# A change to a kernel

A Trainium2 kernel in raw Bass for eight cores. Each change is traced through the code before it is run; then its result is given, and at the end why.

## The inputs

From the reference program:

~~~python
kernel_name = 'mk_seq_preln_d1_jaxref_1024_325dd4'
def setup_inputs(seed: int = 0):
    np.random.seed(seed)
    _w = jnp.asarray
    def _L0_attn_setup():
        import jax, jax.numpy as jnp
        import numpy as np
        DIM = 1024
        HEADS = 16
        GROUPS = 4
        DIM_HEAD = 64
        INNER = HEADS * DIM_HEAD
        KV_DIM = 2 * DIM_HEAD * GROUPS
        B, N = (4, 2048)
        EPS = 1e-06
        def _layernorm(x, scale, bias, eps=EPS):
            mu = jnp.mean(x, axis=-1, keepdims=True)
            var = jnp.mean(jnp.square(x - mu), axis=-1, keepdims=True)
            return (x - mu) * jax.lax.rsqrt(var + eps) * scale + bias
        key = jax.random.key(seed)
        ks = jax.random.split(key, 10)
        lecun = lambda k, shape: jax.random.normal(k, shape, jnp.float32) * (1.0 / np.sqrt(shape[0]))
        return {'x': jax.random.normal(ks[0], (B, N, DIM), jnp.float32), 'ln_scale': jnp.ones((DIM,), jnp.float32), 'ln_bias': jnp.zeros((DIM,), jnp.float32), 'Wq': lecun(ks[1], (DIM, INNER)), 'Wkv': lecun(ks[2], (DIM, KV_DIM)), 'qn_scale': jnp.ones((DIM_HEAD,), jnp.float32), 'qn_bias': jnp.zeros((DIM_HEAD,), jnp.float32), 'kn_scale': jnp.ones((DIM_HEAD,), jnp.float32), 'kn_bias': jnp.zeros((DIM_HEAD,), jnp.float32), 'Wout': lecun(ks[3], (INNER, DIM))}
    _L0_attn_in = _L0_attn_setup()
    def _L0_ffn_setup():
        import jax, jax.numpy as jnp
        import numpy as np
        EMBED_DIM = 1024
        HIDDEN = 4 * EMBED_DIM
        BATCH, SEQ = (4, 4096)
        EPS = 1e-05
        def _quant_weight(w):
            s = jnp.clip(jnp.mean(jnp.abs(w)), EPS, None)
            wq = jnp.clip(jnp.round(w / s), -1.0, 1.0) * s
            return w + jax.lax.stop_gradient(wq - w)
        def _quant_act(x):
            scale = 127.0 / jnp.clip(jnp.max(jnp.abs(x), axis=-1, keepdims=True), EPS, None)
            xq = jnp.clip(jnp.round(x * scale), -128.0, 127.0) / scale
            return x + jax.lax.stop_gradient(xq - x)
        def _bitlinear(x, w):
            return jnp.einsum('bsi,oi->bso', _quant_act(x), _quant_weight(w))
        key = jax.random.key(seed)
        k1, k2, k3 = jax.random.split(key, 3)
        x = jax.random.normal(k1, (BATCH, SEQ, EMBED_DIM), dtype=jnp.float32)
        w1 = jax.random.normal(k2, (HIDDEN, EMBED_DIM), dtype=jnp.float32) * (1.0 / np.sqrt(EMBED_DIM))
        w2 = jax.random.normal(k3, (EMBED_DIM, HIDDEN), dtype=jnp.float32) * (1.0 / np.sqrt(HIDDEN))
        return {'x': x, 'w1': w1, 'w2': w2}
    _L0_ffn_in = _L0_ffn_setup()
    _d = {
        "L0_attn_x": _L0_attn_in["x"],
        "L0_attn_ln_scale": _L0_attn_in["ln_scale"],
        "L0_attn_ln_bias": _L0_attn_in["ln_bias"],
        "L0_attn_Wq": _L0_attn_in["Wq"],
        "L0_attn_Wkv": _L0_attn_in["Wkv"],
        "L0_attn_qn_scale": _L0_attn_in["qn_scale"],
        "L0_attn_qn_bias": _L0_attn_in["qn_bias"],
        "L0_attn_kn_scale": _L0_attn_in["kn_scale"],
        "L0_attn_kn_bias": _L0_attn_in["kn_bias"],
        "L0_attn_Wout": _L0_attn_in["Wout"],
        "L0_ffn_w1": _L0_ffn_in["w1"],
        "L0_ffn_w2": _L0_ffn_in["w2"],
    }
    _x0 = _d["L0_attn_x"]
    _d["L0_attn_x"] = jax.random.normal(jax.random.fold_in(jax.random.key(seed), 1), (16, 2048, 1024), dtype=_x0.dtype)
    del _x0
    return _d
~~~

## The kernel

This version passes the check below. Parts that the changes do not touch are left out, as marked.

~~~python
import numpy as np
import ml_dtypes
from contextlib import ExitStack
import concourse.bass as bass
import concourse.mybir as mybir
from concourse.bass_utils import run_bass_kernel_spmd
from concourse.alu_op_type import AluOpType as OP
F32 = mybir.dt.float32
BF16 = mybir.dt.bfloat16
F16 = mybir.dt.float16
F8 = mybir.dt.float8e4
AF = mybir.ActivationFunctionType
AX = mybir.AxisListType
NSEQ, N, D, NH, NG, DH, HID = 2, 2048, 1024, 16, 4, 64, 4096
NT = NSEQ * N // 128
NB = NSEQ * N // 512
RND = 1536.0
TABLES = "natural_log_exp_and_others"
SLOTS = {"SG": 6, "SH": 4, "LK": 8, "LX": 4, "LAO": 2, "OUT": 4}
DMA = ("CONST", "SG", "SH", "LK", "LX", "LAO", "AOS", "OUT", "SPL", "LXT", "WRO", "WRQ", "WQS", "WOS")
PE_JOBS = ("XT", "KV", "KT", "Q", "QT", "AT", "WO", "YT", "F1", "HT", "F2", "WS")
class Plan:
    def __init__(self):
        self.order = {e: [] for e in ("pe", "act", "dve", "pool", "sp")}
        self.count = {}
        self.value = {}
        self.bank = {}
        self.due = []
        self.now = 0
    def put(self, engine, kind, *ix):
        name = kind + (str(ix[-1] % SLOTS[kind]) if kind in SLOTS else "")
        self.count[name] = self.count.get(name, 0) + 1
        self.value[(kind, *ix)] = (name, self.count[name] * (16 if kind in DMA else 1))
        self.order[engine].append((kind, *ix))
        if kind in PE_JOBS:
            self.bank[(kind, *ix)] = len(self.bank)
    def at(self, delay, engine, kind, *ix):
        self.due.append((self.now + delay, engine, kind, *ix))
    def flush(self, until=None):
        left = []
        for k, (when, *job) in enumerate(self.due):
            if until is not None and tuple(until) in self.value:
                left = left + self.due[k:]
                break
            if when <= self.now or until is not None:
                self.put(*job)
            else:
                left.append((when, *job))
        self.due = left
    def need(self, *job):
        if job not in self.value:
            self.flush(until=job)
        assert job in self.value, job
def make_plan():
    pl = Plan()
    put, at = pl.put, pl.at
    def x_in(b):
        for T in range(4 * b, 4 * b + 4):
            put("sp", "LK", T)
            put("dve", "BN", T)
        put("act", "RX", b)
    def x_norm(b):
        for T in range(4 * b, 4 * b + 4):
            put("dve", "XN", T)
    def xt(b, j):
        put("pe", "XT", b, j)
        put("act" if b < 4 else "dve", "XTE", b, j)
        if j == 3 and b > 0:
            put("sp", "SPL", b)
    def kv(T):
        put("pe", "KV", T)
        put("act", "KVE", T)
        put("dve", "KSQ", T)
        put("dve", "KRD", T)
        if T % 4 == 3:
            put("act", "RK", T // 4)
            for t in range(T - 3, T + 1):
                put("dve", "KN", t)
    def kt(b):
        put("pe", "KT", b)
        put("dve", "KTE", b)
    def q(T, h):
        if T >= 2:
            pl.need("QN", T - 2)
        put("pe", "Q", T, h)
        put("dve", "QE", T, h)
        if h == 1:
            put("pool", "QSQ", T)
            at(1, "dve", "QRD", T)
            at(1, "act", "RQ", T)
            at(2, "dve", "QN", T)
    def qt(T):
        pl.need("QN", T)
        put("pe", "QT", T)
        put("dve", "QTE", T)
    def lao(T):
        put("sp", "LAO", T)
    def at_(T):
        put("pe", "AT", T)
        put("dve", "ATE", T)
    def wo(T, h):
        pl.need("LX", T)
        if T and h == 0:
            pl.need("YQ", T - 1)
        put("pe", "WO", T, h)
        put("dve", "WOE", T, h)
        if h == 1:
            put("dve", "BN3", T)
            at(1, "act", "R3", T)
            at(1, "dve", "YQ", T)
    def yt(T):
        pl.need("YQ", T)
        put("pe", "YT", T)
        put("dve", "YTE", T)
    def f1(T, n):
        if T and n == 0:
            pl.need("HQ", T - 1)
        put("pe", "F1", T, n)
        put("dve", "F1E", T, n)
        if n == 7:
            at(1, "act", "GEL", T)
            at(2, "dve", "HQ", T)
    def ht(T, j):
        pl.need("HQ", T)
        put("pe", "HT", T, j)
        put("dve", "HTE", T, j)
    def f2(T, h, k):
        if k == 0:
            put("pe", "F2", T, h)
        else:
            pl.order["pe"].append(("F2+", T, h, k))
        if k == 3:
            put("dve", "F2E", T, h)
            if h == 1:
                put("sp", "OUT", T)
                if T + 4 < NT:
                    at(1, "sp", "LX", T + 4)
    def F1(T):
        return [(2.0, f1, T, n) for n in range(8)]
    def F2(T):
        return [(2.0, f2, T, h, k) for h in (0, 1) for k in range(4)]
    def HT(T):
        return [(0.6, ht, T, j) for j in range(4)]
    def Q(T):
        return [(2.0, q, T, h) for h in (0, 1)]
    def WO(T):
        return [(2.0, wo, T, h) for h in (0, 1)]
    def sg_user(i):
        if i < 2:
            return ("dve", "WKC", i)
        if i < 6:
            return ("pool", "WQC", i - 2)
        if i < 10:
            return ("act", "WOC", i - 6)
        if i < 42:
            return ("act" if i % 2 else "dve", "WA" if i % 2 else "WD", (i - 10) // 16, (i - 10) % 16)
        return ("dve", "WT", 0, i - 42)
    def weights(i):
        if i < 58:
            job = sg_user(i)
            if job[1] == "WQC":
                put("dve", "WQM", job[2])
            put(*job)
            if job[1] == "WQC" and job[2] == 3:
                put("sp", "WQS", 0)
            if job[1] == "WOC" and job[2] == 3:
                put("sp", "WOS", 0)
            if i in (25, 41):
                put("pe", "WS", job[2])
                put("dve", "WSE", job[2])
            if i + 6 < 58:
                put("sp", "SG", i + 6)
            if i >= 54:
                put("sp", "SH", i - 54)
        else:
            r = i - 58
            put("dve", "WT", 1, r)
            if r + 4 < 16:
                put("sp", "SH", r + 4)
# ... lines 180 to 200 left out
        for T in range(4 * b, 4 * b + 4):
            kv(T)
        weights(2 + b)
        kt(b)
    for T in range(4):
        for h in (0, 1):
            q(T, h)
        if T > 1:
            qt(T - 2)
        for i in range(3):
            weights(6 + 3 * T + i)
    qt(2)
    qt(3)
    x_in(4)
    stream = 18
    tail = []
    for p in range(NB + 2):
        jobs = []
        if p == 0:
            for b in range(4, 8):
                jobs += [(0.0, x_norm, b)]
                if b < 7:
                    jobs += [(0.0, x_in, b + 1)]
                jobs += [(0.6, xt, b, j) for j in range(4)]
                jobs += [(2.0, kv, T) for T in range(4 * b, 4 * b + 4)]
                jobs += [(0.6, kt, b)]
        A = 4 * (p + 1)
        if p < 2:
            jobs += [(0.0, put, "sp", "LXT", p + 1)]
            jobs += Q(A) + Q(A + 1) + [(0.6, qt, A)] + Q(A + 2) + [(0.6, qt, A + 1)] + Q(A + 3)
            jobs += [(0.6, qt, A + 2), (0.6, qt, A + 3)]
            if p == 1:
                jobs += [(0.0, put, "sp", "WRO", 2), (0.0, lao, 0), (0.0, lao, 1)]
                jobs += [(0.0, put, "sp", "LX", t) for t in range(4)]
        else:
            T = 4 * (p - 2)
            jobs += tail[:4] + [(0.6, at_, T), (0.0, lao, T + 2)] + WO(T) + [(0.6, at_, T + 1), (0.0, lao, T + 3)]
            jobs += [(0.6, yt, T)] + WO(T + 1) + F1(T) + tail[4:] + [(0.6, at_, T + 2)]
            jobs += [(0.6, yt, T + 1)] + WO(T + 2) + F1(T + 1) + HT(T) + F2(T) + [(0.6, at_, T + 3)]
            jobs += [(0.6, yt, T + 2)] + WO(T + 3)
            if p < NB - 1:
                jobs += [(0.0, put, "sp", "WRQ", p), (0.0, put, "sp", "LXT", p + 1)]
            jobs += F1(T + 2) + HT(T + 1) + F2(T + 1) + [(0.6, yt, T + 3)]
            if p < NB - 1:
                jobs += Q(A) + Q(A + 1) + Q(A + 2) + [(0.6, qt, A)] + Q(A + 3) + [(0.6, qt, A + 1)]
                jobs += [(0.0, put, "sp", "WRO", p + 1)]
            jobs += F1(T + 3) + HT(T + 2) + F2(T + 2)
            if p < NB - 1:
                jobs += [(0.6, qt, A + 2), (0.6, qt, A + 3)]
            if p <= NB:
                jobs += [(0.0, lao, T + 4), (0.0, lao, T + 5)]
            jobs += HT(T + 3)
            tail = F2(T + 3)
            if p == NB + 1:
                jobs += tail
        total = sum(j[0] for j in jobs)
        pos, spent, granted = 0, 0.0, 0.0
        bonus = 5.0
        base = (total - (4 * bonus if 1 < p < NB else 0)) / 64
        for k in range(64):
            pl.now += 1
            gelu = any(d[2] == "GEL" and d[0] <= pl.now for d in pl.due)
            pl.flush()
            if p < 2 and k % 2 == 0 and stream < 74:
                weights(stream)
                stream += 1
            granted += base + (bonus if gelu and 1 < p < NB else 0.0)
            mid = (spent + granted) / 2
            last = k == 63
            if p < NB:
                i = 128 * p + 2 * k
                for kt2 in (i, i + 1):
                    put("pe", "S", kt2)
                    put("act", "EXP", kt2)
            while pos < len(jobs) and spent + jobs[pos][0] / 2 < mid:
                cost, fn, *args = jobs[pos]
                fn(*args)
                spent += cost
                pos += 1
            if p < NB or (p == NB and k == 0):
                for kt2 in (128 * p + 2 * k - 2, 128 * p + 2 * k - 1):
                    if kt2 >= 0:
                        put("pe", "PV", kt2)
                        if kt2 % 16 == 15:
                            put("dve", "NRM", kt2 // 16)
                        if kt2 % 128 == 127:
                            put("sp", "AOS", kt2 // 128)
            while pos < len(jobs) and (last or spent + jobs[pos][0] / 2 < granted):
                cost, fn, *args = jobs[pos]
                fn(*args)
                spent += cost
                pos += 1
        assert pos == len(jobs)
    pl.now += 9
    pl.flush()
    return pl
class Queue:
    def __init__(self, q, plan, sems):
        self.q, self.plan, self.sems, self.passed = q, plan, sems, {}
    def wait_ge(self, *job):
        name, value = self.plan.value[job]
        if self.passed.get(name, 0) < value:
            self.q.wait_ge(self.sems[name], value)
            self.passed[name] = value
def build_program(detect_races=True):
# ... lines 306 to 309 left out
    x_in = nc.dram_tensor("x", [NSEQ * N, D], F32, kind="ExternalInput").ap()
    wq_in = nc.dram_tensor("wq", [D, D], F32, kind="ExternalInput").ap()
    wkv_in = nc.dram_tensor("wkv", [D, 512], F32, kind="ExternalInput").ap()
    wout_in = nc.dram_tensor("wout", [D, D], F32, kind="ExternalInput").ap()
    w1t_in = nc.dram_tensor("w1t", [D, HID], F32, kind="ExternalInput").ap()
    w2t_in = nc.dram_tensor("w2t", [HID, D], F32, kind="ExternalInput").ap()
    ln2_in = nc.dram_tensor("ln2", [128, 16], F32, kind="ExternalInput").ap()
    qkn_in = nc.dram_tensor("qkn", [128, 4], F32, kind="ExternalInput").ap()
    qkr_in = nc.dram_tensor("qkr", [128, 256], F32, kind="ExternalInput").ap()
    idb_in = nc.dram_tensor("idb", [128, 128], BF16, kind="ExternalInput").ap()
    idh_in = nc.dram_tensor("idh", [128, 128], F16, kind="ExternalInput").ap()
    ones_in = nc.dram_tensor("ones", [128, 128], F32, kind="ExternalInput").ap()
    y_out = nc.dram_tensor("y", [NSEQ * N, D], F32, kind="ExternalOutput").ap()
    scr_x = nc.dram_tensor("scr_x", [NB, 128, 4096], BF16).ap()
    scr_ao = nc.dram_tensor("scr_ao", [NB, 128, 4096], BF16).ap()
    scr_wq = nc.dram_tensor("scr_wq", [128, 8192], BF16).ap()
    scr_wo = nc.dram_tensor("scr_wo", [128, 8192], BF16).ap()
    def sb(name, width, dt):
        return es.enter_context(nc.sbuf_tensor(name, [128, width], dt))[:]
    W1f = sb("W1", 8 * HID, F8)
    W1 = W1f.rearrange("p (c w) -> p c w", w=HID)
    WOB = W1f.bitcast(BF16)[:, 8192:16384]
    W2f = sb("W2", 32 * D, F8)
    W2 = W2f.rearrange("p (c w) -> p c w", w=D)
    WR = sb("WR", 8192, BF16)
    WRc = WR.rearrange("p (c w) -> p c w", w=D)
    K = sb("K", 2 * 2 * N, BF16).rearrange("p (s g n) -> p s g n", s=2, g=2)
    V = sb("V", 2 * 4 * 16 * 65, BF16).rearrange("p (s g k d) -> p s g k d", s=2, g=4, k=16)
    QB = [sb(f"QB{i}", 4096, BF16) for i in range(2)]
    QBc = [a.rearrange("p (c w) -> p c w", w=512) for a in QB]
    WKV = QBc[1]
    P = sb("P", 4 * 1024, BF16).rearrange("p (k w) -> p k w", w=1024)
    AOf = sb("AO", 4 * 1024, BF16)
    AO = AOf.rearrange("p (t w) -> p t w", w=1024)
    XS = sb("XS", 2 * 1024, F32).rearrange("p (k w) -> p k w", w=1024)
    XSb = XS.rearrange("p k w -> p (k w)").bitcast(BF16)
    AOL = XSb[:, 0:2048].rearrange("p (k w) -> p k w", w=1024)
    AOT = XSb[:, 2048:4096].rearrange("p (k c w) -> p k c w", k=2, c=8)
    XQ = sb("XQ", 1024, F32)
    X2 = sb("X2", 4 * 1024, F32).rearrange("p (k w) -> p k w", w=1024)
    XC = sb("XC", 1024, F32)
    YB = sb("YB", 1024, F32)
    YQ = YB.bitcast(F16)[:, 0:1024]
    YT = YB.bitcast(BF16)[:, 1024:2048].rearrange("p (c w) -> p c w", w=128)
    KR = YB.rearrange("p (k w) -> p k w", w=256)
    KS = XC.rearrange("p (k w) -> p k w", w=256)
    H = sb("H", HID, F32)
    HQ = sb("HQ", HID, F16)
    XN = HQ.bitcast(BF16).rearrange("p (t w) -> p t w", w=1024)
    HT = sb("HT", HID, BF16)
    HTc = HT.rearrange("p (c w) -> p c w", w=128)
    HTx = HT.rearrange("p (c w) -> p c w", w=512)
    SG = [W2f.bitcast(F32)[:, 2048 * k:2048 * k + 2048] for k in range(4)] + \
        [H[:, 2048 * k:2048 * k + 2048] for k in range(2)]
    SH = [SG[4], SG[5], HQ.bitcast(F32), HT.bitcast(F32)]
    XK = [X2[:, k] for k in range(4)] + [W1f.bitcast(F32)[:, 1024 * k:1024 * k + 1024] for k in range(4)]
    QH = sb("QH", 2 * 1024, BF16).rearrange("p (k w) -> p k w", w=1024)
    KH = QH[:, 0].rearrange("p (t w) -> p t w", w=256)
# ... lines 368 to 374 left out
    def col(name, width):
        cols[name] = sb("s_" + name, width, F32)
        return cols[name]
    cst = col("cst", 3)
    gtmp = AOf.bitcast(F32)[:, 256:512]
# ... lines 380 to 382 left out
    bs3 = col("bs3", 12)
    mvx = col("mvx", 2 * NT)
    rx = col("rx", NT)
    wsum = col("wsum", 32)
    wmean = col("wmean", 16)
# ... lines 388 to 393 left out
    den = col("den", 16)
    mv3 = col("mv3", 2 * NT)
    r3 = col("r3", NT)
    am3 = col("am3", NT)
    c1 = col("c1", NT)
    c2 = col("c2", NT)
    tmp = col("tmp", 8)
    PS = es.enter_context(nc.psum_tensor("PS", [128, 2 * 1024], F32))[:].rearrange("p (k w) -> p k w", w=1024)
    PV = es.enter_context(nc.psum_tensor("PV", [128, 1024], F32))[:]
    PA = es.enter_context(nc.psum_tensor("PA", [128, 1024], F32))[:]
    PVr = PV.rearrange("p (r w) -> p r w", w=512)
    def bank(dt, *job):
        k = pl.bank[job] % 2
        return PA[:, 512 * k:512 * k + 512] if dt == F32 else \
            PA.bitcast(dt)[:, 1024 * k:1024 * k + 1024]
    CONSUMER = {"XT": "XTE", "KV": "KVE", "KT": "KTE", "Q": "QE", "QT": "QTE", "AT": "ATE", "WO": "WOE",
                "YT": "YTE", "F1": "F1E", "HT": "HTE", "F2": "F2E", "WS": "WSE"}
    by_bank = {n: job for job, n in pl.bank.items()}
    sems = {name: es.enter_context(nc.semaphore("m_" + name)) for name in pl.count}
    vseq = es.enter_context(nc.semaphore("vseq"))
    aseq = es.enter_context(nc.semaphore("aseq"))
    blk = es.enter_context(nc.Block())
    @blk.sync
    def _(q):
        sp = Queue(q, pl, sems)
        for kind, *ix in pl.order["sp"]:
            if kind == "CONST":
                for dst, src in ((idb, idb_in), (idh, idh_in), (ones, ones_in), (ln2, ln2_in),
                                 (qkn, qkn_in), (qkr, qkr_in)):
                    q.dma_start(out=dst, in_=src).then_inc(sems["CONST"], 16)
            elif kind == "SG":
                i, = ix
                slot = SG[i % 6]
                if 6 <= i < 8:
                    sp.wait_ge("WKC", i - 6)
                elif 8 <= i < 12:
                    sp.wait_ge("WQC", i - 8)
                elif 12 <= i < 16:
                    sp.wait_ge("WOC", i - 12)
                elif 16 <= i < 48:
                    sp.wait_ge("WA" if i % 2 else "WD", (i - 16) // 16, (i - 16) % 16)
                elif i >= 48:
                    sp.wait_ge("WT", 0, i - 48)
# ... lines 437 to 440 left out
                elif i < 10 or 26 <= i < 42:
                    w_in, r = (wq_in, i - 2) if i < 6 else (wout_in, i - 6) if i < 10 else (w2t_in, i - 26)
                    q.dma_start(out=slot.rearrange("p (c w) -> p c w", w=1024),
                                in_=w_in[256 * r:256 * r + 256].rearrange("(c p) w -> p c w", p=128)
                                ).then_inc(sems[f"SG{i % 6}"], 16)
                else:
                    r = (i - 10) % 16
                    q.dma_start(out=slot, in_=w1t_in[128 * (r // 2):128 * (r // 2) + 128,
                                                     2048 * (r % 2):2048 * (r % 2) + 2048]
                                ).then_inc(sems[f"SG{i % 6}"], 16)
            elif kind == "SH":
# ... lines 452 to 456 left out
                elif r == 2:
                    sp.wait_ge("XT", 7, 3)
                else:
                    sp.wait_ge("SPL", 7)
                    sp.wait_ge("KV", 31)
# ... lines 462 to 464 left out
            elif kind == "LK":
                T, = ix
                if T >= 8:
                    sp.wait_ge("XN", T - 8)
                q.dma_start(out=XK[T % 8], in_=x_in[128 * T:128 * T + 128]).then_inc(sems[f"LK{T % 8}"], 16)
            elif kind == "LX":
                T, = ix
                if T >= 4:
                    sp.wait_ge("OUT", T - 4)
                else:
                    sp.wait_ge("XN", 31)
                q.dma_start(out=X2[:, T % 4], in_=x_in[128 * T:128 * T + 128]).then_inc(sems[f"LX{T % 4}"], 16)
            elif kind == "AOS":
                p, = ix
                sp.wait_ge("NRM", 8 * p + 7)
                q.dma_start(out=scr_ao[p], in_=AOf).then_inc(sems["AOS"], 16)
            elif kind == "LAO":
                T, = ix
                sp.wait_ge("AOS", T // 4)
                sp.wait_ge("QN", min(4 * (T // 4) + 11, NT - 1))
                if T >= 2:
                    sp.wait_ge("AT", T - 2)
                q.dma_start(out=AOL[:, T % 2], in_=scr_ao[T // 4, :, 1024 * (T % 4):1024 * (T % 4) + 1024]
                            ).then_inc(sems[f"LAO{T % 2}"], 16)
            elif kind == "SPL":
                b, = ix
                sp.wait_ge("XTE", b, 3)
                q.dma_start(out=scr_x[b], in_=HT).then_inc(sems["SPL"], 16)
            elif kind == "LXT":
                b, = ix
                sp.wait_ge("SPL", b)
                if b == 1:
                    sp.wait_ge("KV", 31)
                else:
                    sp.wait_ge("S", 128 * (b - 1) - 1)
                q.dma_start(out=QB[b % 2], in_=scr_x[b]).then_inc(sems["LXT"], 16)
            elif kind == "WQS":
                sp.wait_ge("WQC", 3)
                q.dma_start(out=scr_wq, in_=WR).then_inc(sems["WQS"], 16)
            elif kind == "WOS":
                sp.wait_ge("WOC", 3)
                q.dma_start(out=scr_wo, in_=WOB).then_inc(sems["WOS"], 16)
            elif kind == "WRO":
                p, = ix
                sp.wait_ge("WOS", 0)
                sp.wait_ge("WQS", 0)
                sp.wait_ge("Q", 4 * p + 3, 1)
                q.dma_start(out=WR, in_=scr_wo).then_inc(sems["WRO"], 16)
            elif kind == "WRQ":
                p, = ix
                sp.wait_ge("WO", 4 * p - 5, 1)
                q.dma_start(out=WR, in_=scr_wq).then_inc(sems["WRQ"], 16)
            elif kind == "OUT":
                T, = ix
                sp.wait_ge("F2E", T, 1)
                q.dma_start(out=y_out[128 * T:128 * T + 128], in_=X2[:, T % 4]).then_inc(sems[f"OUT{T % 4}"], 16)
        for T in range(NT - 4, NT):
            sp.wait_ge("OUT", T)
    @blk.tensor
    def _(q):
        pe = Queue(q, pl, sems)
        def free(kind, *ix):
            n = pl.bank[(kind, *ix)]
            if n >= 2:
                was, *wix = by_bank[n - 2]
                pe.wait_ge(CONSUMER[was], *wix)
        q.wait_ge(sems["CONST"], 96)
        for kind, *ix in pl.order["pe"]:
# ... lines 533 to 546 left out
            elif kind == "PV":
# ... lines 548 to 553 left out
                pe.wait_ge("ONES", 0)
                if kt == 0 and u:
                    pe.wait_ge("NRM", u - 1)
                for r in (0, 1):
                    for t in range(4):
                        ins = q.matmul(out=PVr[:, r, 65 * t:65 * t + 65],
                                       lhsT=P[:, i % 4, 512 * r + 128 * t:512 * r + 128 * t + 128],
                                       rhs=V[:, s, 2 * pr + r, kt], start=(kt == 0 and t == 0),
                                       stop=(kt == 15 and t == 3), skip_group_check=True)
                ins.then_inc(sems["PV"], 1)
            elif kind == "XT":
# ... lines 565 to 573 left out
            elif kind == "KV":
                T, = ix
# ... lines 576 to 579 left out
                o = bank(F32, "KV", T)
                xn = QBc[0] if b == 0 else HTx
                for c in range(8):
                    ins = q.matmul(out=o, lhsT=xn[:, c, 128 * t:128 * t + 128], rhs=WKV[:, c],
# ... lines 584 to 595 left out
            elif kind == "Q":
# ... lines 597 to 599 left out
                if p == 0:
                    pe.wait_ge("XTE", 0, 3)
                else:
                    pe.wait_ge("LXT", p)
                if p < 3:
                    pe.wait_ge("WQC", 3)
                else:
                    pe.wait_ge("WRQ", p - 1)
                o = bank(F32, "Q", T, h)
                for c in range(8):
                    ins = q.matmul(out=o, lhsT=QBc[p % 2][:, c, 128 * t:128 * t + 128],
                                   rhs=WRc[:, c, 512 * h:512 * h + 512], start=(c == 0), stop=(c == 7))
                ins.then_inc(sems["Q"], 1)
            elif kind == "QT":
                T, = ix
                free("QT", T)
                pe.wait_ge("QN", T)
                o = bank(BF16, "QT", T)
                for c in range(8):
                    ins = q.transpose(out=o[:, 128 * c:128 * c + 128], in_=QH[:, T % 2, 128 * c:128 * c + 128],
                                      identity=idb)
                ins.then_inc(sems["QT"], 1)
            elif kind == "AT":
                T, = ix
                free("AT", T)
                pe.wait_ge("LAO", T)
                o = bank(BF16, "AT", T)
                for c in range(8):
                    ins = q.transpose(out=o[:, 128 * c:128 * c + 128], in_=AOL[:, T % 2, 128 * c:128 * c + 128],
                                      identity=idb)
                ins.then_inc(sems["AT"], 1)
            elif kind == "WO":
                T, h = ix
                free("WO", T, h)
                pe.wait_ge("ATE", T)
                pe.wait_ge("WRO", min(T // 4 + 2, NB - 1))
                o = bank(F32, "WO", T, h)
                for c in range(8):
                    ins = q.matmul(out=o, lhsT=AOT[:, T % 2, c], rhs=WRc[:, c, 512 * h:512 * h + 512],
                                   start=(c == 0), stop=(c == 7))
                ins.then_inc(sems["WO"], 1)
            elif kind == "YT":
                T, = ix
                free("YT", T)
                pe.wait_ge("YQ", T)
                o = bank(F16, "YT", T)
                for c in range(8):
                    ins = q.transpose(out=o[:, 128 * c:128 * c + 128], in_=YQ[:, 128 * c:128 * c + 128],
                                      identity=idh)
                ins.then_inc(sems["YT"], 1)
            elif kind == "F1":
                T, n = ix
                free("F1", T, n)
                pe.wait_ge("YTE", T)
                pe.wait_ge("WT", 0, 15)
                o = bank(F32, "F1", T, n)
                for c in range(8):
                    ins = q.matmul(out=o, lhsT=YT[:, c], rhs=W1[:, c, 512 * n:512 * n + 512],
                                   start=(c == 0), stop=(c == 7))
                ins.then_inc(sems["F1"], 1)
            elif kind == "HT":
                T, j = ix
                free("HT", T, j)
                pe.wait_ge("HQ", T)
                o = bank(F16, "HT", T, j)
                for c in range(8):
                    ins = q.transpose(out=o[:, 128 * c:128 * c + 128],
                                      in_=HQ[:, 1024 * j + 128 * c:1024 * j + 128 * c + 128], identity=idh)
                ins.then_inc(sems["HT"], 1)
            elif kind in ("F2", "F2+"):
                T, h, k = (*ix, 0) if kind == "F2" else ix
                if k == 0:
                    free("F2", T, h)
                    pe.wait_ge("HTE", T, 3)
                    pe.wait_ge("WT", 1, 15)
                o = bank(F32, "F2", T, h)
                for c in range(8 * k, 8 * k + 8):
                    ins = q.matmul(out=o, lhsT=HTc[:, c], rhs=W2[:, c, 512 * h:512 * h + 512],
                                   start=(c == 0), stop=(c == 31))
                if k == 3:
                    ins.then_inc(sems["F2"], 1)
            elif kind == "WS":
                m, = ix
# ... lines 683 to 689 left out
    def _(q):
        act = Queue(q, pl, sems)
        seq = [0]
        def then(ins):
            ins.then_inc(aseq, 1)
            seq[0] += 1
            q.wait_ge(aseq, seq[0])
        for kind, *ix in pl.order["act"]:
# ... lines 698 to 705 left out
            elif kind == "GEL":
                T, = ix
# ... lines 708 to 723 left out
            elif kind == "XTE":
                b, j = ix
                act.wait_ge("XT", b, j)
                if j == 0 and b >= 2:
                    act.wait_ge("SPL", b - 1)
                    act.wait_ge("KV", 4 * b - 1)
                o = bank(BF16, "XT", b, j)
                xn = QBc[0] if b == 0 else HTx
                for k in (0, 1):
                    c = 2 * j + k
# ... lines 734 to 736 left out
            elif kind == "KVE":
                T, = ix
# ... lines 739 to 754 left out
            elif kind == "RQ":
                T, = ix
# ... lines 757 to 761 left out
            elif kind == "R3":
                T, = ix
# ... lines 764 to 780 left out
    def _(q):
        pool = Queue(q, pl, sems)
        for kind, *ix in pl.order["pool"]:
            if kind == "ONES":
                q.memset(wsum, 0.0)
                for k, v in enumerate((1e-11, 1e-6, 1e-5)):
                    q.memset(cst[:, k:k + 1], v)
                q.memset(V.rearrange("p s g k d -> p (s g k) d")[:, :, 64:65], 1.0).then_inc(sems["ONES"], 1)
            elif kind == "WQC":
                i, = ix
                pool.wait_ge("WQM", i)
                q.tensor_tensor(out=WR[:, 2048 * i:2048 * i + 2048].rearrange("p (g d) -> p g d", d=64),
                                in0=SG[2 + i].rearrange("p (g d) -> p g d", d=64),
                                in1=gmean[:, 32 * i:32 * i + 32].unsqueeze(2).broadcast_to([128, 32, 64]),
                                op=OP.subtract).then_inc(sems["WQC"], 1)
            elif kind == "QSQ":
                T, = ix
                pool.wait_ge("QE", T, 1)
                if T >= 1:
                    pool.wait_ge("QRD", T - 1)
                q.tensor_tensor(out=XQ, in0=XS[:, T % 2], in1=XS[:, T % 2],
                                op=OP.mult).then_inc(sems["QSQ"], 1)
    @blk.vector
    def _(q):
        dve = Queue(q, pl, sems)
        seq = [0]
        def then(ins):
            ins.then_inc(vseq, 1)
            seq[0] += 1
            q.wait_ge(vseq, seq[0])
        q.wait_ge(sems["CONST"], 96)
        for kind, *ix in pl.order["dve"]:
# ... lines 813 to 828 left out
            elif kind == "BND":
# ... lines 830 to 836 left out
                then(q.tensor_tensor(out=g[:, 1:3], in0=g[:, 1:3], in1=g[:, 1:3], op=OP.mult))
                q.tensor_reduce(out=gsum[:, 0:1], in_=g[:, 0], axis=AX.X, op=OP.max, apply_absolute_value=True)
                q.tensor_reduce(out=gsum[:, 3:4], in_=g[:, 3], axis=AX.X, op=OP.add, apply_absolute_value=True)
                q.tensor_reduce(out=gsum[:, 1:3], in_=g[:, 1:3], axis=AX.X, op=OP.add).then_inc(sems["BND"], 1)
# ... lines 841 to 849 left out
            elif kind == "BN":
                T, = ix
# ... lines 852 to 858 left out
            elif kind == "XN":
                T, = ix
# ... lines 861 to 867 left out
            elif kind == "XTE":
                b, j = ix
                dve.wait_ge("XT", b, j)
                if j == 0 and b >= 2:
                    dve.wait_ge("SPL", b - 1)
                    dve.wait_ge("KV", 4 * b - 1)
                o = bank(BF16, "XT", b, j)
                xn = QBc[0] if b == 0 else HTx
                for k in (0, 1):
                    c = 2 * j + k
# ... lines 878 to 880 left out
            elif kind == "KSQ":
                T, = ix
# ... lines 883 to 887 left out
            elif kind == "KRD":
                T, = ix
# ... lines 890 to 893 left out
            elif kind == "KN":
                T, = ix
                b, t = divmod(T, 4)
                dve.wait_ge("RK", b)
                dve.wait_ge("KVE", T)
                if t == 0 and b:
                    dve.wait_ge("KT", b - 1)
                if t == 0 and b == 4:
                    dve.wait_ge("QT", 3)
                k = b % 2 * 16 + 4 * t
# ... lines 904 to 906 left out
                                op=OP.mult).then_inc(sems["KN"], 1)
            elif kind == "KTE":
                b, = ix
                dve.wait_ge("KT", b)
                s, k = divmod(b, 4)
                q.tensor_scalar(out=K[:, s, :, 512 * k:512 * k + 512],
                                in0=bank(BF16, "KT", b).rearrange("p (g n) -> p g n", g=2),
                                scalar1=qkn[:, 2:3], scalar2=qkn[:, 3:4], op0=OP.mult,
                                op1=OP.add).then_inc(sems["KTE"], 1)
            elif kind == "QE":
                T, h = ix
                dve.wait_ge("Q", T, h)
                if T >= 2:
                    dve.wait_ge("QN", T - 2)
                if T >= 12:
                    dve.wait_ge("WO", 4 * (T // 4) - 9, 1)
                q.tensor_copy(out=XS[:, T % 2, 512 * h:512 * h + 512],
                              in_=bank(F32, "Q", T, h)).then_inc(sems["QE"], 1)
            elif kind == "QRD":
                T, = ix
                dve.wait_ge("QSQ", T)
                q.tensor_reduce(out=ssq[:, 16 * (T % 2):16 * (T % 2) + 16],
                                in_=XQ.rearrange("p (g d) -> p g d", d=64),
                                axis=AX.X, op=OP.add).then_inc(sems["QRD"], 1)
            elif kind == "QN":
                T, = ix
                dve.wait_ge("RQ", T)
                if T >= 2:
                    dve.wait_ge("QT", T - 2)
                if T < 8:
                    dve.wait_ge("KT", 4 * (T // 4) + 3)
                q.tensor_tensor(out=QH[:, T % 2].rearrange("p (g d) -> p g d", d=64),
                                in0=XS[:, T % 2].rearrange("p (g d) -> p g d", d=64),
                                in1=rq[:, 16 * (T % 2):16 * (T % 2) + 16].unsqueeze(2).broadcast_to([128, 16, 64]),
                                op=OP.mult).then_inc(sems["QN"], 1)
            elif kind == "QTE":
                T, = ix
                p, t = divmod(T, 4)
                dve.wait_ge("QT", T)
                if p == 0 and t == 0:
                    dve.wait_ge("KV", 3)
                q.tensor_scalar(out=QBc[p % 2][:, :, 128 * t:128 * t + 128],
                                in0=bank(BF16, "QT", T).rearrange("p (c w) -> p c w", w=128),
                                scalar1=qkn[:, 0:1], scalar2=qkn[:, 1:2], op0=OP.mult,
                                op1=OP.add).then_inc(sems["QTE"], 1)
            elif kind == "ATE":
                T, = ix
                dve.wait_ge("AT", T)
                dve.wait_ge("QN", min(4 * (T // 4) + 11, NT - 1))
                if T >= 2:
                    dve.wait_ge("WO", T - 2, 1)
                q.tensor_copy(out=AOT[:, T % 2], in_=bank(BF16, "AT", T).rearrange("p (c w) -> p c w", w=128)
                              ).then_inc(sems["ATE"], 1)
            elif kind == "WOE":
                T, h = ix
                dve.wait_ge("WO", T, h)
                dve.wait_ge("LX", T)
                q.tensor_tensor(out=X2[:, T % 4, 512 * h:512 * h + 512], in0=bank(F32, "WO", T, h),
                                in1=X2[:, T % 4, 512 * h:512 * h + 512], op=OP.add).then_inc(sems["WOE"], 1)
            elif kind == "BN3":
                T, = ix
                dve.wait_ge("WOE", T, 1)
                if T >= 1:
                    dve.wait_ge("YQ", T - 1)
# ... lines 971 to 973 left out
                then(q.tensor_scalar(out=XC, in0=X2[:, T % 4], scalar1=mv3[:, 2 * T:2 * T + 1], scalar2=None,
                                     op0=OP.subtract))
                q.tensor_reduce(out=am3[:, T:T + 1], in_=XC, axis=AX.X, op=OP.max,
                                apply_absolute_value=True).then_inc(sems["BN3"], 1)
            elif kind == "YQ":
                T, = ix
# ... lines 980 to 985 left out
                then(q.tensor_scalar(out=a, in0=am3[:, T:T + 1], scalar1=r3[:, T:T + 1], scalar2=1e-5,
                                     op0=OP.mult, op1=OP.max))
                q.tensor_scalar(out=c1[:, T:T + 1], in0=a, scalar1=wred[:, 2:3], scalar2=None, op0=OP.mult)
                then(q.reciprocal(out=tmp[:, 1:2], in_=a))
# ... lines 990 to 993 left out
            elif kind == "YTE":
                T, = ix
                dve.wait_ge("YT", T)
                if T >= 1:
                    dve.wait_ge("F1", T - 1, 7)
                q.tensor_scalar(out=YT, in0=bank(F16, "YT", T).rearrange("p (c w) -> p c w", w=128), scalar1=-RND,
                                scalar2=None, op0=OP.add).then_inc(sems["YTE"], 1)
            elif kind == "F1E":
                T, n = ix
                dve.wait_ge("F1", T, n)
                dve.wait_ge("YQ", T)
                if T >= 1:
                    dve.wait_ge("HQ", T - 1)
                dve.wait_ge("WT", 1, 15)
                q.tensor_scalar(out=H[:, 512 * n:512 * n + 512], in0=bank(F32, "F1", T, n), scalar1=c1[:, T:T + 1],
                                scalar2=None, op0=OP.mult).then_inc(sems["F1E"], 1)
            elif kind == "HQ":
                T, = ix
                dve.wait_ge("GEL", T)
                dve.wait_ge("WSE", 1)
                if T >= 1:
                    dve.wait_ge("HQ", T - 1)
                    dve.wait_ge("HT", T - 1, 3)
                else:
                    dve.wait_ge("XT", 7, 3)
                a = tmp[:, 4:5]
                then(q.tensor_reduce(out=a, in_=H, axis=AX.X, op=OP.max, apply_absolute_value=True))
                then(q.tensor_scalar(out=a, in0=a, scalar1=1e-5, scalar2=None, op0=OP.max))
                q.tensor_scalar(out=c2[:, T:T + 1], in0=a, scalar1=wred[:, 18:19], scalar2=None, op0=OP.mult)
                then(q.reciprocal(out=tmp[:, 5:6], in_=a))
# ... lines 1024 to 1026 left out
            elif kind == "HTE":
                T, j = ix
                dve.wait_ge("HT", T, j)
                if T >= 1:
                    dve.wait_ge("F2", T - 1, 1)
                else:
                    dve.wait_ge("SPL", 7)
                q.tensor_scalar(out=HT[:, 1024 * j:1024 * j + 1024], in0=bank(F16, "HT", T, j), scalar1=-RND,
                                scalar2=None, op0=OP.add).then_inc(sems["HTE"], 1)
            elif kind == "F2E":
                T, h = ix
                dve.wait_ge("F2", T, h)
                dve.wait_ge("HQ", T)
                q.scalar_tensor_tensor(out=X2[:, T % 4, 512 * h:512 * h + 512], in0=bank(F32, "F2", T, h),
                                       scalar=c2[:, T:T + 1], in1=X2[:, T % 4, 512 * h:512 * h + 512],
                                       op0=OP.mult, op1=OP.add).then_inc(sems["F2E"], 1)
# ... lines 1043 to 1103 left out
def head_order():
    out = []
    for c in range(8):
        a = c if c < 4 else c + 4
        out += list(range(64 * a, 64 * a + 64)) + list(range(64 * a + 256, 64 * a + 320))
    return np.array(out)
def make_inmaps(L):
# ... lines 1111 to 1114 left out
    shared = dict(
# ... lines 1116 to 1123 left out
        qkn=np.ascontiguousarray(np.stack([np.tile(a, 2) for a in norms], axis=1)),
        qkr=np.ascontiguousarray(np.tile(np.concatenate(norms)[None], (128, 1))),
# ... lines 1126 to 1135 left out
def kernel(**inputs):
    nc = build_program()
    maps = make_inmaps(inputs)
    res = run_bass_kernel_spmd(nc, maps, core_ids=list(range(8)))
    out = np.empty((16, N, D), dtype=np.float32)
    for core in range(8):
        out[2 * core:2 * core + 2] = res.results[core]["y"].reshape(NSEQ, N, D)
    return out
~~~

## The check

Each version is built for the chip and then run in the instruction-level simulator with its race detector on. The run must end, and the outputs must be finite and agree with the reference within bounds. A version can fail by a data race, a semaphore race, a deadlock, NaN or inf, wrong values, a read of memory that it has not written, or a refusal by the build. The simulator fills memory that was never written with NaN and refuses most reads of bytes that still belong to an earlier tile.

## Change 1, to the kernel above

~~~diff
--- before.py
+++ after.py
@@ -18,6 +18,8 @@
 TABLES = "natural_log_exp_and_others"
 SLOTS = {"SG": 6, "SH": 4, "LK": 8, "LX": 4, "LAO": 2, "OUT": 4}
 DMA = ("CONST", "SG", "SH", "LK", "LX", "LAO", "AOS", "OUT", "SPL", "LXT", "WRO", "WRQ", "WQS", "WOS")
+TILES = {2: (0, 5), 3: (5, 9), 4: (9, 13), 5: (13, 18), 6: (18, 22), 7: (22, 26), 8: (26, 32)}
+STAGE = {2: 1, 3: 6, 4: 10, 5: 14, 6: 19}
 PE_JOBS = ("XT", "KV", "KT", "Q", "QT", "AT", "WO", "YT", "F1", "HT", "F2", "WS")
 class Plan:
     def __init__(self):
@@ -213,8 +215,7 @@
     qt(3)
     x_in(4)
     stream = 18
-    tail = []
-    for p in range(NB + 2):
+    for p in range(NB + 1):
         jobs = []
         if p == 0:
             for b in range(4, 8):
@@ -230,33 +231,35 @@
             jobs += Q(A) + Q(A + 1) + [(0.6, qt, A)] + Q(A + 2) + [(0.6, qt, A + 1)] + Q(A + 3)
             jobs += [(0.6, qt, A + 2), (0.6, qt, A + 3)]
             if p == 1:
-                jobs += [(0.0, put, "sp", "WRO", 2), (0.0, lao, 0), (0.0, lao, 1)]
+                jobs += [(0.0, put, "sp", "WRO", 1), (0.0, lao, 0), (0.0, lao, 1)]
                 jobs += [(0.0, put, "sp", "LX", t) for t in range(4)]
         else:
-            T = 4 * (p - 2)
-            jobs += tail[:4] + [(0.6, at_, T), (0.0, lao, T + 2)] + WO(T) + [(0.6, at_, T + 1), (0.0, lao, T + 3)]
-            jobs += [(0.6, yt, T)] + WO(T + 1) + F1(T) + tail[4:] + [(0.6, at_, T + 2)]
-            jobs += [(0.6, yt, T + 1)] + WO(T + 2) + F1(T + 1) + HT(T) + F2(T) + [(0.6, at_, T + 3)]
-            jobs += [(0.6, yt, T + 2)] + WO(T + 3)
-            if p < NB - 1:
-                jobs += [(0.0, put, "sp", "WRQ", p), (0.0, put, "sp", "LXT", p + 1)]
-            jobs += F1(T + 2) + HT(T + 1) + F2(T + 1) + [(0.6, yt, T + 3)]
-            if p < NB - 1:
-                jobs += Q(A) + Q(A + 1) + Q(A + 2) + [(0.6, qt, A)] + Q(A + 3) + [(0.6, qt, A + 1)]
-                jobs += [(0.0, put, "sp", "WRO", p + 1)]
-            jobs += F1(T + 3) + HT(T + 2) + F2(T + 2)
-            if p < NB - 1:
-                jobs += [(0.6, qt, A + 2), (0.6, qt, A + 3)]
-            if p <= NB:
-                jobs += [(0.0, lao, T + 4), (0.0, lao, T + 5)]
-            jobs += HT(T + 3)
-            tail = F2(T + 3)
-            if p == NB + 1:
-                jobs += tail
+            for T in range(*TILES[p]):
+                if T == 0:
+                    jobs += [(0.6, at_, 0)] + WO(0)
+                jobs += [(0.6, yt, T)]
+                if T + 1 < NT:
+                    jobs += [(0.6, at_, T + 1)] + WO(T + 1)
+                stage = STAGE.get(p) == T
+                if stage:
+                    jobs += [(0.0, put, "sp", "WRQ", p), (0.0, put, "sp", "LXT", p + 1)]
+                jobs += F1(T)
+                if stage:
+                    jobs += Q(A) + Q(A + 1) + Q(A + 2) + [(0.6, qt, A)] + Q(A + 3) + [(0.6, qt, A + 1)]
+                    jobs += [(0.0, put, "sp", "WRO", p)]
+                    jobs += HT(T - 1) + [(0.6, qt, A + 2)] + F2(T - 1)[:4] + [(0.6, qt, A + 3)]
+                    jobs += [(0.0, lao, T + 2)] + F2(T - 1)[4:]
+                else:
+                    if T + 2 < NT:
+                        jobs += [(0.0, lao, T + 2)]
+                    if T:
+                        jobs += HT(T - 1) + F2(T - 1)
+            if p == NB:
+                jobs += HT(NT - 1) + F2(NT - 1)
         total = sum(j[0] for j in jobs)
         pos, spent, granted = 0, 0.0, 0.0
         bonus = 5.0
-        base = (total - (4 * bonus if 1 < p < NB else 0)) / 64
+        base = (total - (TILES[p][1] - TILES[p][0]) * bonus if 1 < p < NB else total) / 64
         for k in range(64):
             pl.now += 1
             gelu = any(d[2] == "GEL" and d[0] <= pl.now for d in pl.due)
@@ -265,7 +268,7 @@
                 weights(stream)
                 stream += 1
             granted += base + (bonus if gelu and 1 < p < NB else 0.0)
-            mid = (spent + granted) / 2
+            mid = spent if 1 < p < NB and k == 0 else (spent + granted) / 2
             last = k == 63
             if p < NB:
                 i = 128 * p + 2 * k
@@ -413,6 +416,8 @@
     vseq = es.enter_context(nc.semaphore("vseq"))
     aseq = es.enter_context(nc.semaphore("aseq"))
     blk = es.enter_context(nc.Block())
+    def stages(T):
+        return max([2] + [p + 1 for p in STAGE if STAGE[p] + 2 <= T])
     @blk.sync
     def _(q):
         sp = Queue(q, pl, sems)
@@ -481,7 +486,7 @@
             elif kind == "LAO":
                 T, = ix
                 sp.wait_ge("AOS", T // 4)
-                sp.wait_ge("QN", min(4 * (T // 4) + 11, NT - 1))
+                sp.wait_ge("QN", 4 * stages(T) + 3)
                 if T >= 2:
                     sp.wait_ge("AT", T - 2)
                 q.dma_start(out=AOL[:, T % 2], in_=scr_ao[T // 4, :, 1024 * (T % 4):1024 * (T % 4) + 1024]
@@ -508,11 +513,11 @@
                 p, = ix
                 sp.wait_ge("WOS", 0)
                 sp.wait_ge("WQS", 0)
-                sp.wait_ge("Q", 4 * p + 3, 1)
+                sp.wait_ge("Q", 4 * p + 7, 1)
                 q.dma_start(out=WR, in_=scr_wo).then_inc(sems["WRO"], 16)
             elif kind == "WRQ":
                 p, = ix
-                sp.wait_ge("WO", 4 * p - 5, 1)
+                sp.wait_ge("WO", STAGE[p] + 1, 1)
                 q.dma_start(out=WR, in_=scr_wq).then_inc(sems["WRQ"], 16)
             elif kind == "OUT":
                 T, = ix
@@ -632,7 +637,7 @@
                 T, h = ix
                 free("WO", T, h)
                 pe.wait_ge("ATE", T)
-                pe.wait_ge("WRO", min(T // 4 + 2, NB - 1))
+                pe.wait_ge("WRO", stages(T) - 1)
                 o = bank(F32, "WO", T, h)
                 for c in range(8):
                     ins = q.matmul(out=o, lhsT=AOT[:, T % 2, c], rhs=WRc[:, c, 512 * h:512 * h + 512],
@@ -919,7 +924,7 @@
                 if T >= 2:
                     dve.wait_ge("QN", T - 2)
                 if T >= 12:
-                    dve.wait_ge("WO", 4 * (T // 4) - 9, 1)
+                    dve.wait_ge("WO", STAGE[T // 4 - 1] + 1, 1)
                 q.tensor_copy(out=XS[:, T % 2, 512 * h:512 * h + 512],
                               in_=bank(F32, "Q", T, h)).then_inc(sems["QE"], 1)
             elif kind == "QRD":
@@ -952,7 +957,7 @@
             elif kind == "ATE":
                 T, = ix
                 dve.wait_ge("AT", T)
-                dve.wait_ge("QN", min(4 * (T // 4) + 11, NT - 1))
+                dve.wait_ge("QN", 4 * stages(T) + 3)
                 if T >= 2:
                     dve.wait_ge("WO", T - 2, 1)
                 q.tensor_copy(out=AOT[:, T % 2], in_=bank(BF16, "AT", T).rearrange("p (c w) -> p c w", w=128)
~~~

### Trace

1. Hunks in order.
- Constants: adds `TILES` (output tiles per pass) and `STAGE` (the tile at which pass p makes Q for block p+1).
- Loop: `NB + 1` passes instead of `NB + 2`; `tail` removed.
- Job list: `WRO` keys become 1..6; the order of AT, WO, YT, F1, Q, QT, HT, F2 and LAO for p >= 2 is rebuilt. Touches PE and DVE order, PA banks and the XS, HQ, WR, QB buffers.
- Pacing: `base` uses the tile count; `mid = spent` at k = 0 for passes 2..7.
- `stages(T)` is added and used by the LAO, WO and ATE waits.
- `WRO` waits on `Q 4p+7`, `WRQ` on `WO STAGE[p]+1`, and QE on `WO STAGE[T//4-1]+1`.

2. WR contents. First trip: `WRO 1` waits for Q(11,1), the last Q of pass 1. `WO` for T = 0, 1, 2 has stages 2, so it waits for `WRO 1`. At p = 2, STAGE is 1: `WO(2)` is issued, then `WRQ 2` waits for `WO(2,1)`. Q(12..15) have T//4 = 3 and wait for `WRQ 2`. `WRO 2` waits for Q(15,1), and WO(3) has stages(3) = 3, so it waits for `WRO 2`. Last trip, p = 6, T = 19: `WRQ 6` follows WO(20), Q is 28..31, `WRO 6` waits for Q(31,1), and WO(21) waits for `WRO 6`. WR is ordered.

3. XS against AOL/AOT. AOL is the first half of `XSb` (XS slot 0) and AOT the second (slot 1). Could QE(13) overwrite live AOT? It waits for `WO STAGE[2]+1` = WO(2,1), which follows AT(2) and ATE(2). LAO(3) is queued only after the stage and waits for QN 4*3+3 = 15, as does ATE(3). LAO(2) waits for QN 11. The middle trip p = 4 (STAGE 10) gives QE(20) after WO(11,1) and LAO(12) after QN 23. Those lines close it.

4. AO arrival. AOS(p-1) is put at k = 0 of pass p, and `mid = spent` there keeps jobs after it. The highest LAO in pass 2 is 6 (AOS 1), in pass 5 it is 19 (AOS 4), and in pass 7 it is 27 (AOS 6). In pass 8 LAO(28) comes some 21 cost units in, against a base near 4, so it follows AOS 7. No SP cycle shows here.

5. X2 and QB. Iteration T does F2(T-1), so WO(T+1) needs LX(T+1), which needs OUT(T-3), made in iteration T-2. `LXT p+1` waits for S(128p-1), the last reader of that QB parity. Both hold.

6. HQ buffer, DVE order. The `HQ` job has `dve.wait_ge("HT", T - 1, 3)`, and DVE handles its list in order with blocking waits. In which order are HQ(T) on DVE and HT(T-1) on PE placed? In the old list HT(T-1) either followed F1(T) directly, as in `F1(T + 2) + HT(T + 1)`, or preceded it, as with HT(T+3) at the end of a pass. Those 2.4 units fitted within the step of delay before HQ(T).

7. The non-stage branch of the new list keeps `F1(T)`, then LAO (cost 0), then HT(T-1). GEL is due one step after F1(T,7), HQ(T) two steps after, and the step between has the bonus of 5 in passes 2..7. HT(T-1) therefore lands before HQ(T) there.

8. The stage branch differs. It places `F1(T)`, then `Q(A) + Q(A + 1) + Q(A + 2) + [(0.6, qt, A)] + Q(A + 3) + [(0.6, qt, A + 1)]`, and only then `HT(T - 1)`. That is 17.2 units ahead of HT. With p = 2 the total is 25.8 + 4*39.6 + 18.4 = 202.6, so base = (202.6 - 25)/64 = 2.78. The rest of the F1(T,7) step plus the bonus step give about 10.6 units at most. HQ(1) is put at the start of the second step, before HT(0,0..3).

9. Does the placement depend on that pacing? `q(A+2, 0)` calls `pl.need("QN", A)`. The due list received GEL and HQ(1) at F1(1,7), before QRD, RQ and QN(12) were added by q(12,1). `flush(until=...)` walks it in that order, and a timed flush has HQ due no later than QN. So HQ(1) precedes QN(12), and both precede QE(14,0), on DVE whatever the rates are.

10. The PE list after F1(1,7), at p = 2, A = 12: Q(12,0), Q(12,1), Q(13,0), Q(13,1), Q(14,0), Q(14,1), QT(12), Q(15,0), Q(15,1), QT(13), HT(0,0..3). QT(12) has `pe.wait_ge("QN", 12)`, and its `free` waits for QE(14,0), two bank jobs earlier. QN(12) and QE(14,0) stand behind HQ(1) on DVE. HQ(1) waits for HT(0,3), which stands behind QT(12) on PE.

11. Could that HT wait be met already? "HT" is one cumulative semaphore: HT(0,3) is value 4, and no HT runs before HT(0,0), since T = 0 has no HT jobs. `passed` skips a wait only after the same queue has waited for that value, and no earlier DVE wait reached 4: HTE(0,j) follows HT(0,j), and `HQ` for T = 0 waits on `XT 7,3` instead. The cycle is real: PE at or before QT(12), DVE at HQ(1).

12. The remaining stages (T = 6, 10, 14, 19) have the same list shape and would close the same cycle, but the first is met in pass 2. Planning itself completes: `need("HQ", 0)` for HT(0) is met, so nothing is asserted. The left-out GEL lines cannot remove the printed HT wait.

13. Weighing: the weight, XS, AO, X2 and QB hand-overs are ordered. The finding is a PE/DVE cycle in pass 2: HQ(1) waits for HT(0,3), HT(0,3) sits behind QT(12), and QT(12) waits for QN(12), which sits behind HQ(1). It follows from list order alone, so it should occur on every schedule. The forecast is that the run stops in a deadlock before any output is complete.

Verdict before the run: it deadlocks (chance of passing: 4 in 100).

### Result

The version deadlocked.

~~~text
DeadlockException: Deadlock detected!
simulate(): machine quiescent with 5 timeline(s) still parked — deadlock:
  Core 0: DVE waits for PE, PE waits for ACT, ACT waits for DVE.
  Core 0: DVE is stuck at I-25231 (EventSemaphore, just before kernel.py:1025): m_HT (Sem183) is 0 and must be >= 4. PE I-5131 (Matmult, kernel.py:671) would add 1, but comes 107 instructions after I-5024, where PE is stuck; 127 more instructions would add to it.
  Core 0: PE is stuck at I-5024 (EventSemaphore, just before kernel.py:548): m_EXP (Sem150) is 288 and must be >= 289. ACT I-21483 (Activation, kernel.py:709) would add 1, but comes 10 instructions after I-21473, where ACT is stuck; 735 more instructions would add to it.
  Core 0: ACT is stuck at I-21473 (EventSemaphore, just before kernel.py:764): m_QRD (Sem144) is 12 and must be >= 13. DVE I-25243 (TensorReduce, kernel.py:933) would add 1, but comes 12 instructions after I-25231, where DVE is stuck; 19 more instructions would add to it.
  Core 0: PL is stuck at I-24051 (EventSemaphore, just before kernel.py:806): m_QRD (Sem144) is 12 and must be >= 13. DVE I-25243 (TensorReduce, kernel.py:933) would add 1, but comes 12 instructions after I-25231, where DVE is stuck; 19 more instructions would add to it.
  Core 0: SP is stuck at I-295 (EventSemaphore, just before kernel.py:517): m_Q (Sem137) is 29 and must be >= 32. PE I-5038 (Matmult, kernel.py:615) would add 1, but comes 14 instructions after I-5024, where PE is stuck; 34 more instructions would add to it.
~~~

## Trying a fix

Steps 8 to 11 found it: `m_HT` 0, needed 4, is HQ(1) waiting for HT(0,3). PE stops before QT(12), at `m_EXP` 289, because ACT waits for `m_QRD` 13, queued behind HQ(1). HT(T-1) must precede the Q jobs in every stage.

~~~diff
--- before.py
+++ after.py
@@ -246,7 +246,8 @@
                 jobs += F1(T)
                 if stage:
+                    jobs += HT(T - 1)
                     jobs += Q(A) + Q(A + 1) + Q(A + 2) + [(0.6, qt, A)] + Q(A + 3) + [(0.6, qt, A + 1)]
                     jobs += [(0.0, put, "sp", "WRO", p)]
-                    jobs += HT(T - 1) + [(0.6, qt, A + 2)] + F2(T - 1)[:4] + [(0.6, qt, A + 3)]
+                    jobs += [(0.6, qt, A + 2)] + F2(T - 1)[:4] + [(0.6, qt, A + 3)]
                     jobs += [(0.0, lao, T + 2)] + F2(T - 1)[4:]
                 else:
~~~

HT(T-1) costs 2.4 units and directly follows F1(T,7); the next step grants at least 7.4, so it is placed before HQ(T), in all five stages. HTE(T-1) needs only F2(T-2,1), placed earlier, and F2(T-1) still follows. QN(A+2) and QN(A+3) may be flushed sooner, but QT(A) and QT(A+1) precede them. The remaining risk is a left-out scratch buffer that GEL shares with the Q jobs, now close together. Chance of passing: 84 in 100.

The patched version passed the check.

The run confirms that the five stages complete and the outputs agree, and no clash over a GEL scratch buffer showed; the patched version was not run on a chip. The patch cures the fault: HT(T-1) now stands ahead of the Q jobs instead of just before `[(0.6, qt, A + 2)]`. "must precede the Q jobs" is too strong: HT(T-1) before HQ(T) suffices, so HT after Q(A,0) would do. "needs only F2(T-2,1)" is false: HTE also waits for HT, and for tile 0 it waits for SPL(7) instead of an F2.

## Why change 1 failed

The rule comes from the code: each engine block walks one ordered list and stops at every wait, so the job that satisfies a wait must not stand behind something that needs, directly or through other engines, work that the waiter does only after that wait. Before the change, HT followed the next tile's `F1` with no Q job between, or preceded it. A chip would hang too: the Trainium skill's page on debugging hangs names unsatisfiable semaphore waits as a cause.

The trace in hindsight. Steps 8 to 11 decided it. The closing edge differs: step 13 closes the cycle through "QT(12) waits for QN(12)", a dependency that does stand in the code, but PE stopped earlier, before Q(14,1), on EXP, with ACT held by QRD(12).

Step 10 is false as a list: "Q(13,1), Q(14,0), Q(14,1), QT(12)" leaves out the S and PV jobs put at every k, and the reported PE stop, likely S(290), whose lines are left out, is one of them.

The sums 17.2, 202.6, 2.78 and 10.6 recount correctly. The failing run settles that HQ(1) precedes QRD(12). It never reached the later stages of step 12; the patched version ran them with HT moved, so their deadlock in the failing order stays untested.

To carry over. When a reordered job list delays a producer such as `HT(T - 1)` past delayed jobs like HQ, check that nothing ahead of the producer on its in-order list needs, directly or through other engines, work that the waiting engine does only after that wait. Include the interleaved S and EXP jobs in that check.
